# A change to a kernel

A Trainium2 kernel in raw Bass. Each change is traced through the code before it is run; then its result is given, and at the end why.

## The inputs

From the reference program:

~~~python
kernel_name = 'mk_flamingo_gated_d1_seqx_r2_4541a5'
~~~

The reference program's inputs, by name, type and shape:

~~~text
x: float32 [32, 224, 512]
ctx_768: float32 [32, 750, 384]
mask_BxS_bk0: bool [32, 224]
g_xattn: float32 [1]
g_ffn: float32 [1]
L0_xattn_Wq: float32 [512, 512]
L0_xattn_Wkv: float32 [1024, 384]
L0_ffn_w1: float32 [2048, 512]
L0_ffn_b1: float32 [2048]
L0_ffn_w2: float32 [512, 2048]
L0_ffn_b2: float32 [512]
~~~

## The kernel

This version passes the check below. Parts that the changes do not touch are left out, as marked.

~~~python
from contextlib import ExitStack
import concourse.bass as bass
from concourse import mybir
F32, F32R = mybir.dt.float32, mybir.dt.float32r
BF16, F16 = mybir.dt.bfloat16, mybir.dt.float16
I32, U8 = mybir.dt.int32, mybir.dt.uint8
ALU = mybir.AluOpType
ACT = mybir.ActivationFunctionType
AX = mybir.AxisListType
LN_EPS = 1e-5
RMS_EPS = 1e-5
CLIP = 1e-5
LEVELS = 127.0
ROUND = 12582912.0
HALF_BIAS = 1536.0
ROUND_HALF = ROUND + 0x6600
def gated_cross_attention_bit_ffn(nc, x, ctx_t, mask_row, mask_col, g_xattn, g_ffn,
                                  wq_t, wkv_t, w1_t, b1, w2_t, b2, out):
    B, S, D = x.shape
    C, M = ctx_t.shape[1], ctx_t.shape[2]
    F = w1_t.shape[1]
    H = 16
    HD = D // H
    SCALE = HD ** -0.5
    DC, CC, FC = D // 128, C // 128, F // 128
    NBLK = 4
    R = S // NBLK
    HPG = 128 // HD
    NG = H // HPG
    NP = H // 2
    PW = 2 * HD
    RP = 2 * R
    MJ = 6
    MC = M // MJ
    MH = MJ // 2
    BANK = 512
    SEGS = ((0, BANK), (BANK, M))
    QTR = 8
    NQ = B // QTR
    ROWS = B * S
    NT = ROWS // 128
    NX = 4
    FS = F // BANK
    WP = F
# ... lines 45 to 48 left out
    with outer:
        def sem(name):
            return outer.enter_context(nc.semaphore(name))
        def allocator(stack):
            return lambda name, shape, dt=F32: stack.enter_context(nc.sbuf_tensor(name, shape, dt))
        attn_d = nc.dram_tensor("attn_rows", [ROWS, D], F32, kind="Internal").ap()
        vmean_d = nc.dram_tensor("vmean_rows", [B, D], F32, kind="Internal").ap()
        x_flat = x.rearrange("b s d -> (b s) d")
        out_flat = out.rearrange("b s d -> (b s) d")
        psum = outer.enter_context(nc.psum_tensor("psum", [128, 8, BANK], F32))
# ... lines 59 to 64 left out
        w_raw = sb("w_raw", [128, 2 * DC * F])
        stage = w_raw[:, 0:DC * F]
        w_sums = sb("w_sums", [128, 2 * DC])
        w_sum = sb("w_sum", [128, 2])
        w_mean = sb("w_mean", [128, 2])
        w_scale = sb("w_scale", [128, 2])
        w_scales = sb("w_scales", [128, 2, DC])
# ... lines 72 to 122 left out
        a_wq, a_wkv, a_w1 = sem("a_wq"), sem("a_wkv"), sem("a_w1")
# ... lines 124 to 130 left out
        a_w2, a_wsum = sem("a_w2"), sem("a_wsum")
        a_wmm, a_wmean, a_wround = sem("a_wmm"), sem("a_wmean"), sem("a_wround")
# ... lines 133 to 136 left out
        class Path:
            def __init__(self, slot, blocks):
                self.sems = []
                def new(name):
                    self.sems.append(sem(f"p{slot}_{name}"))
                    return self.sems[-1]
# ... lines 143 to 158 left out
        for p in (last, rest):
            primed += p.sems
        def wait(eng, s, value):
            if any(s is t for t in primed):
                value = value + 1
            if not isinstance(value, int) or value > 0:
                eng.wait_ge(s, value)
        class Chain:
            def __init__(self, eng, name):
                self.eng, self.sem, self.n = eng, own[name], 0
            def step(self, ins):
                self.n += 1
                ins.then_inc(self.sem, 1)
                self.eng.wait_ge(self.sem, self.n)
            def end(self):
                self.eng.sem_clear(self.sem)
                self.n = 0
        class Kinds:
            def __init__(self, eng):
                self.eng, self.next = eng, eng.alloc_register("next_kind_" + eng.engine.name)
                wait(eng, a_flag, 4)
                eng.load(self.next, kind[0:1, 0:1])
            def read_ahead(self, b):
                self.eng.load(self.next, kind[0:1, bass.ds(b + 1, 1)])
            def advance(self):
                self.kind = self.eng.snap(self.next)
        def skip(eng, counts):
            for s, n, before in counts:
                wait(eng, s, before)
                eng.sem_inc(s, n)
        def batch_paths(eng, name, b, kinds, shared, first, before_rest, on_rest, after_rest, no_rest, last_block, on_none):
            def counts(p):
                return [(s, n * p.blocks, n * p.blocks * b) for s, n in p.counts[name]]
# ... lines 192 to 202 left out
            with eng.Else():
                kinds.read_ahead(b)
                skip(eng, shared + counts(last) + counts(rest))
                on_none()
        def nothing():
            pass
        def wait_alone(eng, *waits):
            for s, v in waits:
                wait(eng, s, v)
            eng.sem_inc(met[eng.engine.name], 1)
        def rows(t, b, k, n=1):
            return t[bass.ds(b * S + k * R, n * R), :]
        def one_row(t):
            return t.rearrange("(a n) -> a n", a=1)
        with nc.Block() as block:
            @block.sync
            def _(sp):
                def load_y(b):
                    sp.dma_start(y[:], ctx_t[bass.ds(b, 1)].rearrange("a (c p) m -> p (a c) m", p=128)).then_inc(a_y, 16)
                def load_x(p, b, k):
                    sp.dma_start(xa[:, p.slot, :], rows(x_flat, b, k)).then_inc(p.x, 16)
                def store(p, b, n, k):
                    wait(sp, p.on, n + 1)
                    sp.dma_start(rows(attn_d, b, k), attn[:, p.slot, :]).then_inc(p.st, 16)
# ... lines 227 to 242 left out
                def batch(b, more):
                    kinds.advance()
                    if more:
                        wait(sp, a_yl, CC * (b + 1))
                        load_y(b + 1)
                        wait_alone(sp, (last.x, 16 * (b + 1)))
                        wait_alone(sp, (last.xt, b + 1))
                        load_x(last, b + 1, NBLK - 1)
                    def on_rest(n, k):
                        wait_alone(sp, (rest.xt, n))
                        load_x(rest, b, k)
                        store(rest, b, n, k)
                    batch_paths(sp, "sp", b, kinds, [], lambda: kinds.read_ahead(b), nothing, on_rest, nothing, nothing,
                                lambda: store(last, b, b, NBLK - 1), nothing)
# ... lines 257 to 283 left out
            def _(pool):
                ch = Chain(pool, "pool")
                for s in primed:
                    pool.sem_inc(s, 1)
                pool.memset(half[:], -0.5).then_inc(a_const, 1)
                pool.memset(ones[:], 1.0).then_inc(a_const, 1)
                ch.step(pool.memset(ident[:], 0.0))
                ch.step(pool.affine_select(out=ident[:], in_=ident[:], compare_op=ALU.not_equal, fill=1.0, base=0,
                                           pattern=[[-1, 128]], channel_multiplier=1))
                pool.tensor_copy(ident_h[:], ident[:]).then_inc(a_const, 1)
                ch.end()
                def split_y(b):
                    for c in range(CC):
                        wait(pool, a_yh, CC * b + c + 1)
                        pool.tensor_tensor(y_l[:, c, :], y[:, c, :], y_h[:, c, :].bitcast(F32), ALU.subtract).then_inc(a_yl, 1)
                def rstd(p, n):
                    wait_alone(pool, (p.mv, n + 1))
                    ch.step(pool.tensor_scalar(x_var[:], x_mv[:, 1:2], 1.0, LN_EPS, ALU.mult, ALU.add))
                    pool.tensor_tensor(x_rstd[:], x_var[:], half[0:R, :], ALU.pow).then_inc(p.rstd, 1)
                    ch.end()
                def batch(b, more):
                    kinds.advance()
                    def next_y():
                        if more:
                            wait(pool, a_v, MJ * (b + 1))
                            split_y(b + 1)
                    def first():
                        kinds.read_ahead(b)
                        rstd(last, b)
                    def on_rest(n, k):
                        rstd(rest, n)
                    batch_paths(pool, "pool", b, kinds, [], first, nothing, on_rest, nothing, nothing, next_y, next_y)
                wait(pool, a_const, 3)
                split_y(0)
                kinds = Kinds(pool)
                with pool.Fori(0, NQ - 1) as q:
                    with pool.Fori(0, QTR) as t:
                        batch(pool.snap(q * QTR + t), True)
                with pool.Fori((NQ - 1) * QTR, B - 1) as b:
                    batch(b, True)
                batch(B - 1, False)
            @block.scalar
            def _(act):
                def split_y(b, c, at):
                    act.activation(y_h[:, c, :], y[:, c, :], ACT.Copy, accum_out=y_sum[:, c, at]).then_inc(a_yh, 1)
# ... lines 329 to 339 left out
                def turned(p, n):
                    wait(act, p.xt, n + 1)
                    act.activation(xn_t[:], ps_xt, ACT.Copy).then_inc(p.xe, 1)
                def heads(p, n):
                    wait(act, p.q, n + 1)
                    for i in range(HPG):
                        r = slice(HD * i, HD * i + HD)
                        act.activation(q_h[r, p.slot, :, i, :], ps_q[r], ACT.Copy, scale=SCALE).then_inc(p.qh, 1)
# ... lines 348 to 359 left out
                def k_hi(b, g):
                    wait(act, a_k, NG * b + g + 1)
                    act.activation(k_h[:, g, :], ps_score[g % 2], ACT.Copy).then_inc(a_kh, 1)
                def batch(b, more):
                    kinds.advance()
                    def next_y(c):
                        if more:
                            if c == 0:
                                wait(act, a_y, 16 * (b + 2))
                                wait(act, a_v, MJ * (b + 1))
                            split_y(b + 1, c, bass.ds(b + 1, 1))
                    def first():
                        for g in range(2, NG):
                            k_hi(b, g)
                        turned(last, b)
                        def evac_v(j):
                            wait(act, a_v, MJ * b + j + 1)
                            act.activation(v[:, j, :], ps_v[0], ACT.Copy).then_inc(a_va, 1)
                        evac_v(0)
                        kinds.read_ahead(b)
                        heads(last, b)
                        evac_v(2)
                        evac_v(4)
                    def on_rest(n, k):
                        turned(rest, n)
                        heads(rest, n)
                        wait(act, last.rows, b)
                        wait(act, rest.rows, n)
                        attend(rest, n, range(NP + 2), lambda i: None)
                    def last_block():
                        def between(i):
                            if more and i in range(2, 2 + 2 * CC, 2):
                                next_y(i // 2 - 1)
                            if more and i == NP + 1:
                                k_hi(b + 1, 0)
                        wait(act, last.rows, b)
                        attend(last, b, range(NP + 2), between)
                        if more:
                            k_hi(b + 1, 1)
                    def on_none():
                        if more:
                            for c in range(CC):
                                next_y(c)
                            for g in range(2):
                                k_hi(b + 1, g)
                    batch_paths(act, "act", b, kinds, [(a_kh, NG - 2, NG * b + 2), (a_va, MH, MH * b)], first, nothing, on_rest,
                                lambda: wait_alone(act, (rest.rows, rest.blocks * (b + 1))), nothing, last_block, on_none)
                def mean_v(q):
                    wait(act, a_vm, q + 1)
                    wait(act, a_vmd, q * 16)
                    act.activation(vmean[:], ps_vm, ACT.Copy, scale=1.0 / M).then_inc(a_vme, 1)
# ... lines 411 to 422 left out
            def _(dve):
# ... lines 424 to 442 left out
                def layer_norm(p, n, col):
                    x_rows = xa[:, p.slot, :]
                    ch.step(dve.bn_stats(x_stats[:], x_rows))
                    dve.bn_aggr(x_mv[:], x_stats[:]).then_inc(p.mv, 1)
                    wait(dve, p.rstd, n + 1)
                    ch.step(dve.tensor_tensor(x_keep[:], x_rstd[:], mcol[:, bass.ds(col, 1)], ALU.mult))
                    dve.tensor_scalar(x_rows, x_rows, x_mv[:, 0:1], x_keep[:], ALU.subtract, ALU.mult).then_inc(p.xn, 1)
                    ch.end()
                def heads(p, n):
                    for i in range(HPG):
                        r = slice(HD * i, HD * i + HD)
                        wait(dve, p.qh, HPG * n + i + 1)
                        dve.scalar_tensor_tensor(out=q_l[r, p.slot, :, i, :], in0=ps_q[r], scalar=SCALE,
                                                 in1=q_h[r, p.slot, :, i, :].bitcast(F32),
                                                 op0=ALU.mult, op1=ALU.subtract).then_inc(p.ql, 1)
                def negated_max(p, n, i):
                    wait(dve, p.s, n * NP + (i + 1))
                    dve.tensor_reduce(nmax[:, i:i + 1], ps_score[i % 2][0:RP, :], AX.X, ALU.max,
                                      negate=True).then_inc(p.max, 1)
                def attend(p, n, between):
                    n0 = dve.snap(n * NP)
# ... lines 464 to 477 left out
                    dve.tensor_tensor(attn[:, p.slot, :].rearrange("p (m e d) -> p m e d", m=NP, e=2),
                                      ps_rows.rearrange("p (m e d) -> p m e d", m=NP, e=2),
                                      rden[:].rearrange("p (e m a) -> p m e a", e=2, a=1).to_broadcast([R, NP, 2, HD]),
                                      ALU.mult).then_inc(p.on, 1)
                    ch.end()
                def k_lo(b, g):
                    wait(dve, a_kh, NG * b + g + 1)
                    dve.tensor_tensor(k_l[:, g, :], ps_score[g % 2], k_h[:, g, :].bitcast(F32), ALU.subtract).then_inc(a_kl, 1)
                for g in range(2):
                    k_lo(0, g)
                kinds = Kinds(dve)
                def batch(b, more):
                    kinds.advance()
                    def evac_v(j):
                        wait(dve, a_v, MJ * b + j + 1)
                        dve.tensor_copy(v[:, j, :], ps_v[1]).then_inc(a_vd, 1)
                    def first():
                        wait(dve, last.x, 16 * (b + 1))
                        layer_norm(last, b, b * NBLK + NBLK - 1)
                        for g in range(2, NG):
                            k_lo(b, g)
                        heads(last, b)
                        kinds.read_ahead(b)
                        evac_v(1)
                        evac_v(3)
                    def on_rest(n, k):
                        wait(dve, rest.x, 16 * (n + 1))
                        layer_norm(rest, n, b * NBLK + k)
                        heads(rest, n)
                        for i in range(2):
                            negated_max(rest, n, i)
                        attend(rest, n, lambda i: None)
                    def start_last():
                        for i in range(2):
                            negated_max(last, b, i)
                    def no_rest():
                        start_last()
                        evac_v(MJ - 1)
                    def last_block():
                        attend(last, b, lambda i: k_lo(b + 1, 0) if more and i == NP + 1 else None)
                        if more:
                            k_lo(b + 1, 1)
                    def on_none():
                        if more:
                            for g in range(2):
                                k_lo(b + 1, g)
                    batch_paths(dve, "dve", b, kinds, [(a_kl, NG - 2, NG * b + 2), (a_vd, MH, MH * b)], first,
                                lambda: evac_v(MJ - 1), on_rest,
                                start_last, no_rest, last_block, on_none)
                def sum_y(q):
                    wait(dve, a_yh, CC * QTR * (q + 1))
                    wait(dve, a_vm, q)
                    dve.tensor_copy(y_sum8[:], y_sum[:, :, bass.ds(q * QTR, QTR)]).then_inc(a_ys, 1)
                def sum_w(t):
                    wait(dve, a_w1, 16)
                    wait(dve, a_w2, 16)
                    dve.tensor_reduce(w_sums[:, bass.ds(t, 1)], w_raw[:, bass.ds(t * WP, WP)], AX.X, ALU.add,
                                      apply_absolute_value=True).then_inc(a_wsum, 1)
                def mean_w():
                    wait(dve, a_wsum, 2 * DC)
                    dve.tensor_reduce(w_sum[:], w_sums[:].rearrange("p (i c) -> p i c", i=2), AX.X, ALU.add).then_inc(a_wsum, 1)
                    wait(dve, a_wmm, 1)
                    dve.tensor_scalar(w_mean[:], ps_w, 1.0 / (F * D), CLIP, ALU.mult, ALU.max).then_inc(a_wmean, 1)
                    wait(dve, a_wmean, 1)
                    dve.reciprocal(w_scale[:], w_mean[:]).then_inc(a_wmean, 1)
                    wait(dve, a_wmean, 2)
                    for i in range(2):
                        dve.tensor_copy(w_scales[:, i, :], w_scale[:, i:i + 1].to_broadcast([128, DC])).then_inc(a_wmean, 1)
                with dve.Fori(0, NQ - 1) as q:
                    with dve.Fori(0, QTR) as t:
                        batch(dve.snap(q * QTR + t), True)
                        with dve.If(q < 1):
                            sum_w(t)
                        with dve.Else():
                            part = w_raw[:, bass.ds(t * WP, WP)]
                            with dve.If(q < 2):
                                wait(dve, a_wmean, 4)
                                dve.tensor_scalar(part, part, w_scales[:].rearrange("p i c -> p (i c)")[:, bass.ds(t, 1)], ROUND,
                                                  ALU.mult, ALU.add).then_inc(a_wround, 1)
                            with dve.Else():
                                wait(dve, a_wround, t + 1)
                                dve.tensor_scalar(part, part, ROUND - 1.0, ROUND + 1.0, ALU.max, ALU.min).then_inc(a_wround, 1)
                    sum_y(q)
                    with dve.If(q < 1):
                        mean_w()
                with dve.Fori((NQ - 1) * QTR, B - 1) as b:
                    batch(b, True)
                sum_y(NQ - 1)
                batch(B - 1, False)
            @block.tensor
            def _(pe):
                wait(pe, a_const, 3)
                wait(pe, a_wlo, 1)
                def split_product(out, h, l, rh, rl, first, last_, segs=None):
                    for n, (a, r) in enumerate(((h, rh), (h, rl), (l, rh))):
                        for s0, s1 in segs or ((None, None),):
                            mm = pe.matmul(out[:, s0:s1], a, r[:, s0:s1], start=first and n == 0, stop=last_ and n == 2)
                    return mm
                def turn(p, n):
                    wait_alone(pe, (p.xn, n + 1))
                    for c in range(DC):
                        mm = pe.transpose(ps_xt[:, R * c:R * c + R], xa[:, p.slot, 128 * c:128 * c + 128], ident[0:R, 0:R])
                    mm.then_inc(p.xt, 1)
                def query(p, n):
                    wait(pe, p.xe, n + 1)
                    for g in range(NG):
                        for c in range(DC):
                            mm = pe.matmul(ps_q[:, g, :], wq_s[:, c, 128 * g:128 * g + 128], xn_t[:, R * c:R * c + R],
                                           start=(c == 0), stop=(c == DC - 1))
                    mm.then_inc(p.q, 1)
                def scores(p, n0, i):
                    if i >= 2:
                        wait(pe, p.exp, n0 + (i - 1))
                    g, e = i // 2, 2 * (i % 2)
                    qh = q_h[:, p.slot, g, e:e + 2, :].rearrange("p e r -> p (e r)")
                    ql = q_l[:, p.slot, g, e:e + 2, :].rearrange("p e r -> p (e r)")
                    split_product(ps_score[i % 2][0:RP], qh, ql, k_h[:, g, :], k_l[:, g, :],
                                  True, True, SEGS).then_inc(p.s, 1)
                def attend(p, n, between):
                    n0 = pe.snap(n * NP)
# ... lines 598 to 632 left out
                def project_k(b, g, chunks=range(CC)):
                    for c in chunks:
                        w = slice(128 * g, 128 * g + 128)
                        mm = split_product(ps_score[g % 2], wkv_h[:, c, w], wkv_l[:, c, w],
                                           y_h[:, c, :], y_l[:, c, :], c == 0, c == CC - 1, SEGS)
                    if c == CC - 1:
                        mm.then_inc(a_k, 1)
                def batch(b, more):
                    kinds.advance()
                    def project_v(j):
                        if j < 2:
                            wait(pe, last.pd if j else last.pa, NP * b)
                        else:
                            wait(pe, a_vd if j % 2 else a_va, MH * b + j // 2)
                        for c in range(CC):
                            m = slice(MC * j, MC * j + MC)
                            mm = split_product(ps_v[j % 2], y_h[:, c, m], y_l[:, c, m],
                                               wkv_h[:, c, D:], wkv_l[:, c, D:], c == 0, c == CC - 1)
                        mm.then_inc(a_v, 1)
# ... lines 652 to 665 left out
                    def on_rest(n, k):
                        wait(pe, rest.on, n)
                        wait(pe, last.ql, HPG * (b + 1))
                        turn(rest, n)
                        query(rest, n)
                        wait(pe, rest.ql, HPG * (n + 1))
                        wait(pe, rest.exp, NP * n)
                        for i in range(2):
                            scores(rest, n * NP, i)
                        attend(rest, n, wait_v)
                    def wait_v(i):
                        if i == 2:
                            wait(pe, a_va, MH * (b + 1))
                            wait(pe, a_vd, MH * (b + 1))
                    def start_last():
                        wait(pe, last.ql, HPG * (b + 1))
                        for i in range(2):
                            scores(last, b * NP, i)
                    def after_rest():
                        wait(pe, rest.exp, NP * rest.blocks * (b + 1))
                        wait(pe, rest.pa, NP * rest.blocks * (b + 1))
                        wait(pe, rest.pd, NP * rest.blocks * (b + 1))
                        wait(pe, rest.on, rest.blocks * (b + 1))
                        start_last()
                    def no_rest():
                        start_last()
                        project_v(MJ - 1)
                    def last_block():
                        def fill(i):
                            wait_v(i)
                            if i == NP:
                                wait(pe, a_yl, CC * (b + 2))
                                wait(pe, last.exp, NP * b + NP - 1)
                                project_k(b + 1, 0)
                            elif i == NP + 2:
                                wait(pe, last.exp, NP * (b + 1))
                                project_k(b + 1, 1, (0,))
                            elif i == NP + 3:
                                project_k(b + 1, 1, (1,))
# ... lines 705 to 707 left out
                    def on_none():
                        if more:
                            wait(pe, a_yl, CC * (b + 2))
                            wait(pe, a_kl, NG * b + 2)
                            for g in range(2):
                                project_k(b + 1, g)
# ... lines 714 to 716 left out
                def mean_v(q, done):
                    wait(pe, a_ys, q + 1)
                    wait(pe, last.on, done)
                    for c in range(CC):
                        mm = pe.matmul(ps_vm, y_sum8[:, c, :], wv[:, c, :], start=(c == 0), stop=(c == CC - 1))
                    mm.then_inc(a_vm, 1)
                    wait_alone(pe, (a_vme, q + 1))
# ... lines 724 to 727 left out
                with pe.Fori(0, NQ - 1) as q:
# ... lines 729 to 731 left out
                    with pe.If(q < 1):
                        wait(pe, a_wsum, 2 * DC + 1)
                        pe.matmul(ps_w, ones[:], w_sum[:], start=True, stop=True).then_inc(a_wmm, 1)
                        wait(pe, a_wmean, 1)
                        pe.sem_inc(met["PE"], 1)
                with pe.Fori((NQ - 1) * QTR, B - 1) as b:
# ... lines 738 to 746 left out
        w_gated = sb("w_gated", [128, 1])
# ... lines 748 to 751 left out
        x1 = sb("x1", [128, NX, D])
        xc = sb("xc", [128, 2, D])
        x_st, x_mv2 = sb("x_st", [128, 6]), sb("x_mv2", [128, 2, 2])
        cols = sb("cols", [128, 2, 16])
        xq = sb("xq", [128, 2, D])
        xq_t = sb("xq_t", [128, 2, DC * 128], BF16)
        hid = sb("hid", [128, 2, F])
# ... lines 759 to 761 left out
        yo = sb("yo", [128, 2, D])
        (NEGM, FVAR, FAC, XMAX, XCLIP, XINV, XS, XDEQ, HSS, HMS, HR, HMAX, HCLIP, HINV, HS, HDEQ) = range(16)
        halves = psum[:].bitcast(F16)
        ps_ht = [halves[:, 4 + g, :] for g in range(2)]
        ps_y = psum[:, 6, :]
# ... lines 767 to 769 left out
        b_st = [sem(f"b_st{i}") for i in range(2)]
        b_const, b_wg, b_b2 = sem("b_const"), sem("b_wg"), sem("b_b2")
        b_wq1, b_wq2 = sem("b_wq1"), sem("b_wq2")
        t_x1, t_x1b = sem("t_x1"), sem("t_x1b")
        t_mv, t_fac, t_xc, t_xq = sem("t_mv"), sem("t_fac"), sem("t_xc"), sem("t_xq")
        t_xt, t_xe, t_h, t_he = sem("t_xt"), sem("t_xe"), sem("t_h"), sem("t_he")
        t_g, t_ss, t_ms, t_hr, t_hs = sem("t_g"), sem("t_ss"), sem("t_ms"), sem("t_hr"), sem("t_hs")
        t_hq, t_ht, t_ha, t_hd = sem("t_hq"), sem("t_ht"), sem("t_ha"), sem("t_hd")
        t_y, t_yo = sem("t_y"), sem("t_yo")
        def exists(k):
            return not isinstance(k, int) or 0 <= k < NT
        def is_step(s, n):
            return isinstance(s, int) and s == n
        def run_steps(eng, step):
            full = (NT - 2) // NX
            for s in range(-2, NX):
                step(s, s, 0)
            with eng.Fori(1, full) as u:
                for j in range(NX):
                    step(eng.snap(u * NX + j), j, u)
            for s in range(full * NX, NT + 1):
                step(s, s - full * NX, full)
        with nc.Block() as block:
            @block.sync
            def _(sp):
                def load(k, slot):
                    for t, src in ((xb, x_flat), (ab, attn_d)):
                        sp.dma_start(t[:, slot, :], src[bass.ds(k * 128, 128), :]).then_inc(b_ld[slot], 16)
                def store(k, half_):
                    wait(sp, t_yo, k + 1)
                    sp.dma_start(out_flat[bass.ds(k * 128, 128), :], yo[:, half_, :]).then_inc(b_st[half_], 16)
                load(0, 0)
                load(1, 1)
                sp.dma_start(b1_row[:], one_row(b1).to_broadcast([128, F])).then_inc(b_bias, 16)
                sp.dma_start(b2_row[:], one_row(b2).to_broadcast([128, D])).then_inc(b_bias, 16)
                for k in range(2, NX):
                    load(k, k)
                with sp.Fori(1, NT // NX) as u:
                    for j in range(NX):
                        wait(sp, t_x1, u * NX + j - NX + 1)
                        load(u * NX + j, j)
                        store(u * NX + j - NX, j % 2)
                for k in range(NT - NX, NT):
                    store(k, k % 2)
                for s in b_st:
                    wait(sp, s, 16 * (NT // 2))
            @block.gpsimd
            def _(pool):
                ch = Chain(pool, "pool")
                pool.memset(round_col[:, 0:1], ROUND).then_inc(b_const, 1)
                pool.memset(round_col[:, 1:2], ROUND_HALF).then_inc(b_const, 1)
                def step(s, j, u):
                    if is_step(s, 0):
                        wait(pool, b_bias, 32)
                        pool.tensor_scalar(b2_gated[:], b2_row[:], gates[:, 1:2], 1.0, ALU.mult, ALU.mult).then_inc(b_b2, 1)
                        wait(pool, b_b2, 1)
                    k = s + 2
                    if exists(k):
                        slot, c = (j + 2) % NX, cols[:, j % 2, :]
                        wait_alone(pool, (b_ld[slot], 32 * (u + (j + 2) // NX + 1)), (t_yo, k - NX + 1))
                        ch.step(pool.tensor_scalar(ab[:, slot, :], ab[:, slot, :], gates[:, 0:1], 1.0, ALU.mult, ALU.mult))
                        pool.tensor_tensor(x1[:, slot, :], xb[:, slot, :], ab[:, slot, :], ALU.add).then_inc(t_x1, 1)
                        ch.end()
                        wait_alone(pool, (t_mv, k + 1))
                        ch.step(pool.tensor_scalar(c[:, FVAR:FVAR + 1], x_mv2[:, j % 2, 1:2], 1.0 + RMS_EPS, LN_EPS * RMS_EPS,
                                                   ALU.mult, ALU.add))
                        pool.tensor_tensor(c[:, FAC:FAC + 1], c[:, FVAR:FVAR + 1], half[:], ALU.pow).then_inc(t_fac, 1)
                        ch.end()
                    if exists(s):
                        c = cols[:, j % 2, :]
                        wait(pool, t_ms, s + 1)
                        pool.tensor_tensor(c[:, HR:HR + 1], c[:, HMS:HMS + 1], half[:], ALU.pow).then_inc(t_hr, 1)
                        wait(pool, t_xq, s + 1)
                        pool.tensor_tensor(x1[:, j % NX, :], x1[:, j % NX, :], b2_gated[:], ALU.add).then_inc(t_x1b, 1)
                run_steps(pool, step)
            @block.scalar
            def _(act):
                wait(act, b_const, 2)
                w2_flat = w2_q[:].rearrange("p c n -> p (c n)")
                def step(s, j, u):
                    c = cols[:, j % 2, :]
                    if is_step(s, 0):
                        act.activation(w2_flat, w_raw[:, DC * F:], ACT.Copy, bias=-ROUND).then_inc(b_wq2, 1)
                    if exists(s):
                        for i in range(FS):
                            seg = hid[:, j % 2, BANK * i:BANK * i + BANK]
                            wait(act, t_he, FS * s + (i + 1))
                            act.activation(seg, seg, ACT.Gelu).then_inc(t_g, 1)
                    if exists(s - 1):
                        wait(act, t_ht, 2 * s)
                        act.activation(hq_t[:, (j - 1) % 2, F // 2:], ps_ht[1], ACT.Copy, bias=-HALF_BIAS).then_inc(t_ha, 1)
                    if exists(s):
                        wait(act, t_g, FS * s + FS)
                        wait(act, t_ss, s)
                        act.activation(junk[:], hid[:, j % 2, :], ACT.Square, accum_out=c[:, HSS:HSS + 1]).then_inc(t_ss, 1)
                    if exists(s + 2):
                        wait(act, t_mv, s + 3)
                        wait(act, t_xq, s + 1)
                        act.activation(xc[:, j % 2, :], x1[:, (j + 2) % NX, :], ACT.Identity,
                                       bias=c[:, NEGM:NEGM + 1]).then_inc(t_xc, 1)
                    if exists(s):
                        wait(act, t_hs, s + 1)
                        act.activation(hq[:, j % 2, :], hid[:, j % 2, :], ACT.Identity, scale=c[:, HS:HS + 1],
                                       bias=round_col[:, 1:2]).then_inc(t_hq, 1)
                run_steps(act, step)
            @block.vector
            def _(dve):
                ch = Chain(dve, "dve")
                dve.tensor_scalar(w1_q[:].rearrange("p c n -> p (c n)"), stage, ROUND, 1.0, ALU.subtract, ALU.mult).then_inc(b_wq1, 1)
                dve.tensor_tensor(w_gated[:], w_mean[:, 1:2], gates[:, 1:2], ALU.mult).then_inc(b_wg, 1)
                wait(dve, b_wg, 1)
                def step(s, j, u):
                    c, slot = cols[:, j % 2, :], (j + 2) % NX
                    if is_step(s, 0):
                        wait(dve, b_bias, 32)
                    if exists(s):
                        wait(dve, t_hq, s - 1)
                        for i in range(FS):
                            wait(dve, t_h, FS * s + (i + 1))
                            n = slice(BANK * i, BANK * i + BANK)
                            dve.scalar_tensor_tensor(out=hid[:, j % 2, n], in0=psum[:, i, :], scalar=c[:, XDEQ:XDEQ + 1],
                                                     in1=b1_row[:, n], op0=ALU.mult, op1=ALU.add).then_inc(t_he, 1)
                    if exists(s + 1):
                        wait(dve, t_xt, s + 2)
                        dve.tensor_scalar(xq_t[:, (j + 1) % 2, :], ps_x, HALF_BIAS, 1.0, ALU.subtract, ALU.mult).then_inc(t_xe, 1)
                    if exists(s - 1):
                        wait(dve, t_ht, 2 * s - 1)
                        dve.tensor_scalar(hq_t[:, (j - 1) % 2, 0:F // 2], ps_ht[0], HALF_BIAS, 1.0,
                                          ALU.subtract, ALU.mult).then_inc(t_hd, 1)
                    if exists(s + 2):
                        wait(dve, t_x1, s + 3)
                        ch.step(dve.bn_stats(x_st[:], x1[:, slot, :]))
                        ch.step(dve.bn_aggr(x_mv2[:, j % 2, :], x_st[:]))
                        dve.tensor_scalar(c[:, NEGM:NEGM + 1], x_mv2[:, j % 2, 0:1], -1.0, None, ALU.mult).then_inc(t_mv, 1)
                        ch.end()
                    if exists(s):
                        wait(dve, t_g, FS * s + FS)
                        ch.step(dve.tensor_reduce(c[:, HMAX:HMAX + 1], hid[:, j % 2, :], AX.X, ALU.max, apply_absolute_value=True))
                        wait(dve, t_ss, s + 1)
                        dve.tensor_scalar(c[:, HMS:HMS + 1], c[:, HSS:HSS + 1], 1.0 / F, RMS_EPS, ALU.mult, ALU.add).then_inc(t_ms, 1)
                    if exists(s + 2):
                        wait(dve, t_xc, s + 3)
                        ch.step(dve.tensor_reduce(c[:, XMAX:XMAX + 1], xc[:, j % 2, :], AX.X, ALU.max, apply_absolute_value=True))
                    if exists(s):
                        wait(dve, t_hr, s + 1)
                        ch.step(dve.tensor_scalar(c[:, HCLIP:HCLIP + 1], c[:, HMAX:HMAX + 1], c[:, HR:HR + 1], CLIP, ALU.mult, ALU.max))
                        ch.step(dve.reciprocal(c[:, HINV:HINV + 1], c[:, HCLIP:HCLIP + 1]))
                        dve.tensor_scalar(c[:, HS:HS + 1], c[:, HINV:HINV + 1], LEVELS, c[:, HR:HR + 1], ALU.mult, ALU.mult).then_inc(t_hs, 1)
                        ch.step(dve.tensor_scalar(c[:, HDEQ:HDEQ + 1], c[:, HCLIP:HCLIP + 1], 1.0 / LEVELS, w_gated[:], ALU.mult, ALU.mult))
                    if exists(s + 2):
                        wait(dve, t_fac, s + 3)
                        ch.step(dve.tensor_scalar(c[:, XCLIP:XCLIP + 1], c[:, XMAX:XMAX + 1], c[:, FAC:FAC + 1], CLIP, ALU.mult, ALU.max))
                        ch.step(dve.reciprocal(c[:, XINV:XINV + 1], c[:, XCLIP:XCLIP + 1]))
                        ch.step(dve.tensor_scalar(c[:, XDEQ:XDEQ + 1], c[:, XCLIP:XCLIP + 1], 1.0 / LEVELS, w_mean[:, 0:1], ALU.mult, ALU.mult))
                        ch.step(dve.tensor_scalar(c[:, XS:XS + 1], c[:, XINV:XINV + 1], LEVELS, c[:, FAC:FAC + 1], ALU.mult, ALU.mult))
                        wait(dve, t_xt, s + 1)
                        dve.tensor_scalar(xq[:, j % 2, :], xc[:, j % 2, :], c[:, XS:XS + 1], ROUND_HALF, ALU.mult, ALU.add).then_inc(t_xq, 1)
                    ch.end()
                    if exists(s - 1):
                        p = (j - 1) % 2
                        wait(dve, t_y, s)
                        wait(dve, t_x1b, s)
                        wait(dve, b_st[p], 16 * (2 * u + (j - 3) // 2 + 1))
                        dve.scalar_tensor_tensor(out=yo[:, p, :], in0=ps_y, scalar=cols[:, p, HDEQ:HDEQ + 1],
                                                 in1=x1[:, (j - 1) % NX, :], op0=ALU.mult, op1=ALU.add).then_inc(t_yo, 1)
                run_steps(dve, step)
            @block.tensor
            def _(pe):
                def low_halves(t, n):
                    return t.bitcast(F16).rearrange("p (n e) -> p n e", e=2)[:, 128 * n:128 * n + 128, 0]
                def step(s, j, u):
                    if exists(s):
                        if is_step(s, 0):
                            wait(pe, b_wq1, 1)
                        wait(pe, t_xe, s + 1)
                        for i in range(FS):
                            wait(pe, t_he, FS * s + (i + 1 - FS))
                            for c in range(DC):
                                mm = pe.matmul(psum[:, i, :], xq_t[:, j % 2, 128 * c:128 * c + 128],
                                               w1_q[:, c, BANK * i:BANK * i + BANK], start=(c == 0), stop=(c == DC - 1))
                            mm.then_inc(t_h, 1)
                    if exists(s + 1):
                        wait(pe, t_xq, s + 2)
                        wait(pe, t_xe, s + 1)
                        for c in range(DC):
                            mm = pe.transpose(ps_x[:, 128 * c:128 * c + 128], low_halves(xq[:, (j + 1) % 2, :], c), ident_h[:])
                        mm.then_inc(t_xt, 1)
                    if exists(s - 1):
                        p = (j - 1) % 2
                        wait(pe, t_hq, s)
                        for g, read in enumerate((t_hd, t_ha)):
                            wait(pe, read, s - 1)
                            for c in range(FC // 2):
                                mm = pe.transpose(ps_ht[g][:, 128 * c:128 * c + 128],
                                                  low_halves(hq[:, p, :], FC // 2 * g + c), ident_h[:])
                            mm.then_inc(t_ht, 1)
                        wait(pe, t_yo, s - 1)
                        if is_step(s, 1):
                            wait(pe, b_wq2, 1)
                        for c in range(FC):
                            if c % (FC // 2) == 0:
                                wait(pe, t_ha if c else t_hd, s)
                            mm = pe.matmul(ps_y, hq_t[:, p, 128 * c:128 * c + 128], w2_q[:, c, :],
                                           start=(c == 0), stop=(c == FC - 1))
                        mm.then_inc(t_y, 1)
                run_steps(pe, step)
_LAUNCH = ("x", "ctx_t", "mask_row", "mask_col", "g_xattn", "g_ffn", "wq_t", "wkv_t", "w1_t", "b1", "w2_t", "b2")
def kernel(x, ctx_768, mask_BxS_bk0, g_xattn, g_ffn, L0_xattn_Wq, L0_xattn_Wkv,
# ... lines 978 to 990 left out
    for name in _LAUNCH:
        a = np.ascontiguousarray(laid_out[name])
        arrays["in_" + name] = a
        args.append(nc.dram_tensor("in_" + name, a.shape, mybir.dt.from_np(a.dtype), kind="ExternalInput").ap())
    out = nc.dram_tensor("out_rows", x.shape, F32, kind="ExternalOutput").ap()
# ... lines 996 to 999 left out
~~~

## The check

Each version is built for the chip and then run in the instruction-level simulator with its race detector on. The run must end, and the outputs must be finite and agree with the reference within bounds. A version can fail by a data race, a semaphore race, a deadlock, NaN or inf, wrong values, a read of memory that it has not written, or a refusal by the build. The simulator fills memory that was never written with NaN and refuses most reads of bytes that still belong to an earlier tile. The race detector takes semaphore waits and drains, with what follows from them, as order. Queue order serves between TensorE's matmuls and transposes, except in the row-tile case below; on another engine it does not order a compute instruction's write after an earlier compute instruction's read, whatever the distance. It also counts as data races, when nothing orders them, two engines on one PSUM bank and 32-partition quadrant, reads included; two matmuls from different row tiles of one tiling mode into one bank and quadrant; and two Pool instructions in which different Q7 cores both read or both write the same 16 partitions, the cores being counted from each operand's start partition. A wait on an engine's compute instruction covers its earlier compute instructions. Most reads of SBUF or PSUM bytes last written under another tensor's name are refused, padding included.

## Change 1, to the kernel above

~~~diff
--- before.py
+++ after.py
@@ -170,6 +170,12 @@
                 self.n += 1
                 ins.then_inc(self.sem, 1)
                 self.eng.wait_ge(self.sem, self.n)
+            def start(self, ins):
+                self.n += 1
+                ins.then_inc(self.sem, 1)
+                return self.n
+            def after(self, n):
+                self.eng.wait_ge(self.sem, n)
             def end(self):
                 self.eng.sem_clear(self.sem)
                 self.n = 0
@@ -486,7 +492,7 @@
                 for g in range(2):
                     k_lo(0, g)
                 kinds = Kinds(dve)
-                def batch(b, more):
+                def batch(b, more, weights=nothing):
                     kinds.advance()
                     def evac_v(j):
                         wait(dve, a_v, MJ * b + j + 1)
@@ -499,6 +505,7 @@
                         heads(last, b)
                         kinds.read_ahead(b)
                         evac_v(1)
+                        weights()
                         evac_v(3)
                     def on_rest(n, k):
                         wait(dve, rest.x, 16 * (n + 1))
@@ -518,6 +525,7 @@
                         if more:
                             k_lo(b + 1, 1)
                     def on_none():
+                        weights()
                         if more:
                             for g in range(2):
                                 k_lo(b + 1, g)
@@ -528,11 +536,21 @@
                     wait(dve, a_yh, CC * QTR * (q + 1))
                     wait(dve, a_vm, q)
                     dve.tensor_copy(y_sum8[:], y_sum[:, :, bass.ds(q * QTR, QTR)]).then_inc(a_ys, 1)
-                def sum_w(t):
-                    wait(dve, a_w1, 16)
-                    wait(dve, a_w2, 16)
-                    dve.tensor_reduce(w_sums[:, bass.ds(t, 1)], w_raw[:, bass.ds(t * WP, WP)], AX.X, ALU.add,
-                                      apply_absolute_value=True).then_inc(a_wsum, 1)
+                def weights(q, t):
+                    part = w_raw[:, bass.ds(t * WP, WP)]
+                    with dve.If(q < 1):
+                        wait(dve, a_w1, 16)
+                        wait(dve, a_w2, 16)
+                        dve.tensor_reduce(w_sums[:, bass.ds(t, 1)], part, AX.X, ALU.add,
+                                          apply_absolute_value=True).then_inc(a_wsum, 1)
+                    with dve.Else():
+                        with dve.If(q < 2):
+                            wait(dve, a_wmean, 4)
+                            dve.tensor_scalar(part, part, w_scales[:].rearrange("p i c -> p (i c)")[:, bass.ds(t, 1)], ROUND,
+                                              ALU.mult, ALU.add).then_inc(a_wround, 1)
+                        with dve.Else():
+                            wait(dve, a_wround, t + 1)
+                            dve.tensor_scalar(part, part, ROUND - 1.0, ROUND + 1.0, ALU.max, ALU.min).then_inc(a_wround, 1)
                 def mean_w():
                     wait(dve, a_wsum, 2 * DC)
                     dve.tensor_reduce(w_sum[:], w_sums[:].rearrange("p (i c) -> p i c", i=2), AX.X, ALU.add).then_inc(a_wsum, 1)
@@ -545,18 +563,7 @@
                         dve.tensor_copy(w_scales[:, i, :], w_scale[:, i:i + 1].to_broadcast([128, DC])).then_inc(a_wmean, 1)
                 with dve.Fori(0, NQ - 1) as q:
                     with dve.Fori(0, QTR) as t:
-                        batch(dve.snap(q * QTR + t), True)
-                        with dve.If(q < 1):
-                            sum_w(t)
-                        with dve.Else():
-                            part = w_raw[:, bass.ds(t * WP, WP)]
-                            with dve.If(q < 2):
-                                wait(dve, a_wmean, 4)
-                                dve.tensor_scalar(part, part, w_scales[:].rearrange("p i c -> p (i c)")[:, bass.ds(t, 1)], ROUND,
-                                                  ALU.mult, ALU.add).then_inc(a_wround, 1)
-                            with dve.Else():
-                                wait(dve, a_wround, t + 1)
-                                dve.tensor_scalar(part, part, ROUND - 1.0, ROUND + 1.0, ALU.max, ALU.min).then_inc(a_wround, 1)
+                        batch(dve.snap(q * QTR + t), True, lambda: weights(q, t))
                     sum_y(q)
                     with dve.If(q < 1):
                         mean_w()
@@ -775,7 +782,7 @@
         t_xt, t_xe, t_h, t_he = sem("t_xt"), sem("t_xe"), sem("t_h"), sem("t_he")
         t_g, t_ss, t_ms, t_hr, t_hs = sem("t_g"), sem("t_ss"), sem("t_ms"), sem("t_hr"), sem("t_hs")
         t_hq, t_ht, t_ha, t_hd = sem("t_hq"), sem("t_ht"), sem("t_ha"), sem("t_hd")
-        t_y, t_yo = sem("t_y"), sem("t_yo")
+        t_y, t_ye, t_yo = sem("t_y"), sem("t_ye"), sem("t_yo")
         def exists(k):
             return not isinstance(k, int) or 0 <= k < NT
         def is_step(s, n):
@@ -787,7 +794,7 @@
             with eng.Fori(1, full) as u:
                 for j in range(NX):
                     step(eng.snap(u * NX + j), j, u)
-            for s in range(full * NX, NT + 1):
+            for s in range(full * NX, NT + 2):
                 step(s, s - full * NX, full)
         with nc.Block() as block:
             @block.sync
@@ -823,6 +830,10 @@
                         wait(pool, b_bias, 32)
                         pool.tensor_scalar(b2_gated[:], b2_row[:], gates[:, 1:2], 1.0, ALU.mult, ALU.mult).then_inc(b_b2, 1)
                         wait(pool, b_b2, 1)
+                    if exists(s - 2):
+                        wait(pool, t_ye, s - 1)
+                        wait(pool, t_x1b, s - 1)
+                        pool.tensor_tensor(yo[:, j % 2, :], yo[:, j % 2, :], x1[:, (j - 2) % NX, :], ALU.add).then_inc(t_yo, 1)
                     k = s + 2
                     if exists(k):
                         slot, c = (j + 2) % NX, cols[:, j % 2, :]
@@ -835,6 +846,8 @@
                                                    ALU.mult, ALU.add))
                         pool.tensor_tensor(c[:, FAC:FAC + 1], c[:, FVAR:FVAR + 1], half[:], ALU.pow).then_inc(t_fac, 1)
                         ch.end()
+                        wait_alone(pool, (t_xq, s + 1))
+                        pool.tensor_scalar(xc[:, j % 2, :], x1[:, slot, :], c[:, NEGM:NEGM + 1], 1.0, ALU.add, ALU.mult).then_inc(t_xc, 1)
                     if exists(s):
                         c = cols[:, j % 2, :]
                         wait(pool, t_ms, s + 1)
@@ -862,15 +875,15 @@
                         wait(act, t_g, FS * s + FS)
                         wait(act, t_ss, s)
                         act.activation(junk[:], hid[:, j % 2, :], ACT.Square, accum_out=c[:, HSS:HSS + 1]).then_inc(t_ss, 1)
-                    if exists(s + 2):
-                        wait(act, t_mv, s + 3)
-                        wait(act, t_xq, s + 1)
-                        act.activation(xc[:, j % 2, :], x1[:, (j + 2) % NX, :], ACT.Identity,
-                                       bias=c[:, NEGM:NEGM + 1]).then_inc(t_xc, 1)
                     if exists(s):
                         wait(act, t_hs, s + 1)
                         act.activation(hq[:, j % 2, :], hid[:, j % 2, :], ACT.Identity, scale=c[:, HS:HS + 1],
                                        bias=round_col[:, 1:2]).then_inc(t_hq, 1)
+                    if exists(s - 1):
+                        p = (j - 1) % 2
+                        wait(act, t_y, s)
+                        wait(act, b_st[p], 16 * (2 * u + (j - 3) // 2 + 1))
+                        act.activation(yo[:, p, :], ps_y, ACT.Copy, scale=cols[:, p, HDEQ:HDEQ + 1]).then_inc(t_ye, 1)
                 run_steps(act, step)
             @block.vector
             def _(dve):
@@ -902,36 +915,49 @@
                         ch.step(dve.bn_aggr(x_mv2[:, j % 2, :], x_st[:]))
                         dve.tensor_scalar(c[:, NEGM:NEGM + 1], x_mv2[:, j % 2, 0:1], -1.0, None, ALU.mult).then_inc(t_mv, 1)
                         ch.end()
-                    if exists(s):
+                    hidden, ahead = exists(s), exists(s + 2)
+                    if hidden:
                         wait(dve, t_g, FS * s + FS)
-                        ch.step(dve.tensor_reduce(c[:, HMAX:HMAX + 1], hid[:, j % 2, :], AX.X, ALU.max, apply_absolute_value=True))
+                        hmax = ch.start(dve.tensor_reduce(c[:, HMAX:HMAX + 1], hid[:, j % 2, :], AX.X, ALU.max,
+                                                          apply_absolute_value=True))
                         wait(dve, t_ss, s + 1)
                         dve.tensor_scalar(c[:, HMS:HMS + 1], c[:, HSS:HSS + 1], 1.0 / F, RMS_EPS, ALU.mult, ALU.add).then_inc(t_ms, 1)
-                    if exists(s + 2):
+                    if ahead:
                         wait(dve, t_xc, s + 3)
-                        ch.step(dve.tensor_reduce(c[:, XMAX:XMAX + 1], xc[:, j % 2, :], AX.X, ALU.max, apply_absolute_value=True))
-                    if exists(s):
+                        xmax = ch.start(dve.tensor_reduce(c[:, XMAX:XMAX + 1], xc[:, j % 2, :], AX.X, ALU.max,
+                                                          apply_absolute_value=True))
+                    if hidden:
                         wait(dve, t_hr, s + 1)
-                        ch.step(dve.tensor_scalar(c[:, HCLIP:HCLIP + 1], c[:, HMAX:HMAX + 1], c[:, HR:HR + 1], CLIP, ALU.mult, ALU.max))
-                        ch.step(dve.reciprocal(c[:, HINV:HINV + 1], c[:, HCLIP:HCLIP + 1]))
+                        ch.after(hmax)
+                        hclip = ch.start(dve.tensor_scalar(c[:, HCLIP:HCLIP + 1], c[:, HMAX:HMAX + 1], c[:, HR:HR + 1], CLIP,
+                                                           ALU.mult, ALU.max))
+                    if ahead:
+                        wait(dve, t_fac, s + 3)
+                        ch.after(xmax)
+                        xclip = ch.start(dve.tensor_scalar(c[:, XCLIP:XCLIP + 1], c[:, XMAX:XMAX + 1], c[:, FAC:FAC + 1], CLIP,
+                                                           ALU.mult, ALU.max))
+                    if hidden:
+                        ch.after(hclip)
+                        hinv = ch.start(dve.reciprocal(c[:, HINV:HINV + 1], c[:, HCLIP:HCLIP + 1]))
+                    if ahead:
+                        ch.after(xclip)
+                        xinv = ch.start(dve.reciprocal(c[:, XINV:XINV + 1], c[:, XCLIP:XCLIP + 1]))
+                    if hidden:
+                        dve.tensor_scalar(c[:, HDEQ:HDEQ + 1], c[:, HCLIP:HCLIP + 1], 1.0 / LEVELS, w_gated[:], ALU.mult, ALU.mult)
+                        ch.after(hinv)
                         dve.tensor_scalar(c[:, HS:HS + 1], c[:, HINV:HINV + 1], LEVELS, c[:, HR:HR + 1], ALU.mult, ALU.mult).then_inc(t_hs, 1)
-                        ch.step(dve.tensor_scalar(c[:, HDEQ:HDEQ + 1], c[:, HCLIP:HCLIP + 1], 1.0 / LEVELS, w_gated[:], ALU.mult, ALU.mult))
-                    if exists(s + 2):
-                        wait(dve, t_fac, s + 3)
-                        ch.step(dve.tensor_scalar(c[:, XCLIP:XCLIP + 1], c[:, XMAX:XMAX + 1], c[:, FAC:FAC + 1], CLIP, ALU.mult, ALU.max))
-                        ch.step(dve.reciprocal(c[:, XINV:XINV + 1], c[:, XCLIP:XCLIP + 1]))
-                        ch.step(dve.tensor_scalar(c[:, XDEQ:XDEQ + 1], c[:, XCLIP:XCLIP + 1], 1.0 / LEVELS, w_mean[:, 0:1], ALU.mult, ALU.mult))
-                        ch.step(dve.tensor_scalar(c[:, XS:XS + 1], c[:, XINV:XINV + 1], LEVELS, c[:, FAC:FAC + 1], ALU.mult, ALU.mult))
+                    if ahead:
+                        ch.after(xinv)
+                        xs = ch.start(dve.tensor_scalar(c[:, XS:XS + 1], c[:, XINV:XINV + 1], LEVELS, c[:, FAC:FAC + 1],
+                                                        ALU.mult, ALU.mult))
+                        xdeq = ch.start(dve.tensor_scalar(c[:, XDEQ:XDEQ + 1], c[:, XCLIP:XCLIP + 1], 1.0 / LEVELS, w_mean[:, 0:1],
+                                                          ALU.mult, ALU.mult))
                         wait(dve, t_xt, s + 1)
+                        ch.after(xs)
                         dve.tensor_scalar(xq[:, j % 2, :], xc[:, j % 2, :], c[:, XS:XS + 1], ROUND_HALF, ALU.mult, ALU.add).then_inc(t_xq, 1)
-                    ch.end()
-                    if exists(s - 1):
-                        p = (j - 1) % 2
-                        wait(dve, t_y, s)
-                        wait(dve, t_x1b, s)
-                        wait(dve, b_st[p], 16 * (2 * u + (j - 3) // 2 + 1))
-                        dve.scalar_tensor_tensor(out=yo[:, p, :], in0=ps_y, scalar=cols[:, p, HDEQ:HDEQ + 1],
-                                                 in1=x1[:, (j - 1) % NX, :], op0=ALU.mult, op1=ALU.add).then_inc(t_yo, 1)
+                        ch.after(xdeq)
+                    if hidden or ahead:
+                        ch.end()
                 run_steps(dve, step)
             @block.tensor
             def _(pe):
@@ -963,7 +989,7 @@
                                 mm = pe.transpose(ps_ht[g][:, 128 * c:128 * c + 128],
                                                   low_halves(hq[:, p, :], FC // 2 * g + c), ident_h[:])
                             mm.then_inc(t_ht, 1)
-                        wait(pe, t_yo, s - 1)
+                        wait(pe, t_ye, s - 1)
                         if is_step(s, 1):
                             wait(pe, b_wq2, 1)
                         for c in range(FC):
~~~

### Trace

1. Diff, hunk by hunk.
 - `Chain` gains `start` (increment, return count) and `after` (wait for a count).
 - Phase one, DVE: the weight work (`w_raw`, `w_sums`, `w_scales`; `a_wsum`, `a_wmean`, `a_wround`) moves from after `batch` into `first`, between `evac_v(1)` and `evac_v(3)`, and to the head of `on_none`.
 - New semaphore `t_ye`; the tail of `run_steps` gains a step, s = NT+1.
 - Pool: adds `x1` into `yo` for tile s-2 (inc `t_yo`) and now makes `xc` (inc `t_xc`).
 - ACT: loses `xc` and gains the `ps_y` to `yo` copy (bank 6, inc `t_ye`).
 - DVE: loses the `yo` work; the two scale chains over `cols` are interleaved.
 - PE: waits for `t_ye` instead of `t_yo`.

2. Weight work, count. Is it done once per batch? `first` holds one `weights()` and `on_none` another. The branch lines of `batch_paths` are partly left out; the printed `Else` calls `on_none` once. One run per t gives `a_wsum` = 8 after q = 0, if 2*DC is QTR as the passing code needs. `mean_w` still follows the inner loop, and its `a_wmean` values 1 to 4 come before q = 1, where `wait(dve, a_wmean, 4)` is met. At q = 2, `wait(dve, a_wround, t + 1)` is met by q = 1's eight increments. No count changes.

3. Weight work, waiting earlier. Can `wait(dve, a_w1, 16)` inside batch 0 lock? It would if the load were issued only after batch 0's `store(last, ...)`. The issuing lines are left out, so nothing printed shows that. For order on DVE, q = 1 rewrites `part` after q = 0's read: `mean_w` waits `a_wsum` 8, which covers it. In `on_none` the work now precedes `k_lo`, whose increments are awaited later, so more is covered than before.

4. `xc` on Pool. At step s it writes tile s+2 into `xc[:, j % 2, :]`. Earlier readers are the reduce and `xq` of tile s, covered by `wait_alone(pool, (t_xq, s + 1))`. Its inputs: `x1` is Pool's own write, covered through `t_mv` k+1, since DVE waited `t_x1` s+3 first; NEGM is the very instruction that increments `t_mv`. When is NEGM rewritten? By DVE at step s+2, after `t_x1` s+5, which comes after this Pool instruction. A [128,1] scalar and an immediate on SBUF is the form already used with `gates`; GpSimd touches no PSUM here.

5. x1b. Pool's add of `b2_gated` into tile s waits `t_xq` s+1. DVE waited `t_xc` s+1 before that, so the Pool read of the same `x1` is finished.

6. `yo` and x1 slots. At s = 2, Pool waits `t_ye` 1 and `t_x1b` 1, then adds x1[0] into yo[0], inc `t_yo` to 1. Next, k = 4 writes slot (2+2)%4 = 0, the slot just read. Does anything order that write after the read? `(t_yo, k - NX + 1)` is `t_yo` ≥ 1, exactly this add. At s = 6, j = 2, u = 1: `t_yo` ≥ 5, the add of tile 4. At s = NT+1, j = 5: yo[1], x1[3], tile NT-1, which matches.

7. ACT copy. At s it writes yo[(j-1)%2] for tile s-1 after `t_y` s and the store of tile s-3 (s = 3, j = 3, u = 0: 16*(0+0+1) = 16 on b_st[0], tile 0's store). That store waited `t_yo`, so Pool's read and write of the half are covered too. On bank 6, PE waits `t_ye` s-1 before tile s-1's matmuls, hence after the copy of tile s-2; no other engine reads that bank in the printed lines. A PSUM source and an SBUF scale pointer are things an ACTIVATE takes, according to the Trainium skill's ScalarE page.

8. HDEQ without an increment. Is it visible to ACT? It is issued before HS, which increments `t_hs`; ACT waited `t_hs` for that tile at step s-1 (before `hq`), and a wait on an engine's compute instruction covers its earlier compute instructions. Overwrite: DVE writes HDEQ(s+1) after waiting `t_hr` s+2; Pool's HR(s+1) comes after its `wait(pool, t_ye, s)`, so the copy reading HDEQ(s-1) is done.

9. Interleaved chain. The skill says the DRAIN does not make a same-engine read after write safe, so each read needs a wait. With both parts: hmax 1, xmax 2, hclip 3, xclip 4, hinv 5, xinv 6, xs 7, xdeq 8. HCLIP reads after ≥1; XCLIP after ≥2; HINV and HDEQ after ≥3; XINV and XDEQ after ≥4; HS after ≥5; XS after ≥6; `xq` after ≥7. All increments come from one strict-FIFO engine, so each value has one meaning. `ch.after(xdeq)` sees 8 before the clear. At s = -2: xmax 1, xclip 2, xinv 3, xs 4, xdeq 5. At s = NT-2: hmax 1, hclip 2, hinv 3, and `after(hinv)` sees the last. At s = NT nothing is started and no clear occurs.

10. Reuse of columns two steps later. HDEQ's read of HCLIP is covered by `after(xs)`; where that is absent (s ≥ NT-2) the parity is never written again. XCLIP is covered by `after(xdeq)`, XINV by `after(xs)`. XS, read by `xq`: at the next step DVE waits `t_xt` for that tile, which needs its `t_xq`. HINV and HS: `wait(dve, t_hq, s - 1)` two steps on follows ACT's `t_hs` wait. XDEQ was read in `t_he` instructions, and DVE waited `t_g`. HR and FAC are rewritten by Pool after later `t_ms` and `t_mv`.

11. Removed waits. DVE no longer waits `t_y`. What then protects `hq_t` half 0 of tile s-1 from PE's reads for tile s-3? `t_ht` 2s-1 is from PE step s, after PE step s-2's matmuls, so it covers them. `xq_t` is held by the `t_h` waits. ACT lost `t_mv` and `t_xq`: HSS(s) against DVE's read of HSS(s-2) is covered by `t_he`, and `hq_t` half 1 by `t_ht`.

12. Deadlock walk at a middle s. Pool: `t_ye` s-1 needs the end of ACT step s-1; that needs `t_y` s-1 from PE step s-1, and the store of tile s-4, which needs `t_yo` s-3 from Pool step s-2. Pool's load of s+2 precedes store(s-2) on SP and waits only `t_x1` s-1, with store(s-3) before it needing Pool step s-1. DVE needs `t_xc` s+3; Pool needs `t_mv` s+3, issued earlier on DVE, and `t_xq` s+1, two DVE steps back. `t_hr` follows `t_ms`, issued before DVE's `t_xc` wait. ACT's `t_hs` then comes, and its `t_y` s needs `t_hq` s and `t_ye` s-1, both from the previous ACT step. Every edge points backwards.

13. Values: y·scale then + x1 is the same sum, and (x − mean)·1 is unchanged, within fp32 rounding.

14. Forecast: a pass. The riskiest new access is Pool's rewrite of the `x1` slot just read for `yo`, closed by `(t_yo, k - NX + 1)`; next is unsignalled HDEQ, closed by `t_hs`. What remains is the unseen place of the w1/w2 loads against the earlier `a_w1`/`a_w2` waits, and the unseen part of `batch_paths`.

Verdict before the run: it passes the check (chance of passing: 84 in 100).

### Result

The version passed the check.

## Why change 1 passed

A near version failed with a data race:

~~~text
RaceCondition: Single-core race (core 0)
READ(x1) without proper synchronization with prior op WRITE(x1) which is Pool instruction #617, but this READ is only synchronized with Pool instructions through #616.
Prior Instruction I-6333 :  PL TensorTensor wait:S[t_xq]>=56 out=[dt.float32@x1_set+1536:[[2048, 128], [1, 512]]] in=[dt.float32@x1_set+1536:[[2048, 128], [1, 512]], dt.float32@b2_gated_set:[[512, 128], [1, 512]]] op=AluOpType.add  update:S[t_x1b]++1
[cut]
~~~

From that version to this one:

~~~diff
--- before.py
+++ after.py
@@ -833,4 +833,5 @@
                     if exists(s - 2):
                         wait(pool, t_ye, s - 1)
+                        wait(pool, t_x1b, s - 1)
                         pool.tensor_tensor(yo[:, j % 2, :], yo[:, j % 2, :], x1[:, (j - 2) % NX, :], ALU.add).then_inc(t_yo, 1)
                     k = s + 2
~~~

The delicate place is Pool's read of `x1` in the new `yo` add, after Pool itself has added `b2_gated` to the same slot. Before the change DVE held `wait(dve, t_x1b, s)`. The change removes that and puts `wait(pool, t_x1b, s - 1)` before Pool's add.

The near version lacks only that line. Its message names the write with `S[t_xq]>=56`, so s = 55, at `x1_set+1536`, which is slot 3. The reader of that slot is likely the add at s = 57. That is step NT+1 if NT is 56, a value inferred and not printed.

Without the line, most tiles are still covered. In middle steps a `ch.step` of the next Pool step waits on a later Pool instruction. At s = 55 and 56, `t_ye` s-1 follows `hq` of that ACT step, hence `t_hs`, `t_hr` and an HR issued after the `b2_gated` add. At s = 57 the copy behind `t_ye` 56 has no newer `hq` before it. Its chain reaches only HR of tile 55, likely #616, while the add is #617.

The rule is the stated check: order comes from semaphore waits and drains, a wait on an engine's compute instruction covers its earlier compute instructions, and Pool's queue order did not serve, as the message shows. `t_x1b` ≥ 56 names #617 itself.

On a chip. No chip run of this version is shown, and a pass in the simulator leaves that open.

The trace in hindsight. The forecast was right. Step 6 came nearest: it lists "waits `t_ye` 1 and `t_x1b` 1" and reaches s = NT+1, but never asks whether Pool's read follows Pool's own `b2_gated` write. It spends its question on the later slot rewrite, and step 5 treats only the write against the earlier `xc` read. Step 14 then ranks the slot rewrite and HDEQ first and omits the access that the near run shows to be fragile. Step 3 rested on left-out loads of w1 and w2, and step 2 on left-out lines of `batch_paths`; the pass settles both for the simulator, including the absence of a deadlock there.

To carry over. When a read of a shared buffer moves onto the engine that also wrote it, check for a wait on that write itself, and trace the last tiles, where the chains and later waits that covered it by accident have ended.
